# A change to a kernel

A Trainium2 kernel in Tile. Each change is traced through the code before it is run; then its result is given, and at the end why.

## The inputs

From the reference program:

~~~python
kernel_name = 'mk_adj_preln_d2_adj_256_8f8e17'
def setup_inputs(seed: int = 0):
    np.random.seed(seed)
    _w = jnp.asarray
    def _rec_inputs():
        import jax
        import jax.numpy as jnp
        _gk = jax.random.key(seed)
        x = -0.0005207 + 1.001 * jax.random.normal(jax.random.fold_in(_gk, 1), (8, 2048, 256), jnp.float32)
        _w = (1.0 + jnp.arange(2048, dtype=jnp.float32)) ** -0.5
        _w = _w / _w.mean()
        _pij = jnp.clip(0.0078125 * _w[:, None] * _w[None, :], 0.0, 1.0)
        _a = jax.random.uniform(jax.random.fold_in(_gk, 2), (2048, 2048)) < _pij
        adj = _a.astype(jnp.int32)
        return x, adj
    x, adj = _rec_inputs()
    def _L0_gnn_setup():
        import jax, jax.numpy as jnp
        import numpy as np
        import math
        CHUNK = 256
        NUM_HEADS = 4
        EPS = 1e-05
        key = jax.random.key(seed)
        ks = jax.random.split(key, 12)
        B, N, F = (4, 2048, 256)
        x = jax.random.normal(ks[0], (B, N, F), dtype=jnp.float32)
        adj_matrix = jax.random.randint(ks[1], (N, N), 0, 2, dtype=jnp.int32)
        s = 1.0 / math.sqrt(F)
        Wq = jax.random.normal(ks[2], (F, F), dtype=jnp.float32) * s
        bq = jnp.zeros((F,), dtype=jnp.float32)
        Wk = jax.random.normal(ks[3], (F, F), dtype=jnp.float32) * s
        bk = jnp.zeros((F,), dtype=jnp.float32)
        Wv = jax.random.normal(ks[4], (F, F), dtype=jnp.float32) * s
        bv = jnp.zeros((F,), dtype=jnp.float32)
        Wo = jax.random.normal(ks[5], (F, F), dtype=jnp.float32) * s
        bo = jnp.zeros((F,), dtype=jnp.float32)
        gamma = jnp.ones((F,), dtype=jnp.float32)
        beta = jnp.zeros((F,), dtype=jnp.float32)
        return {'x': x, 'adj_matrix': adj_matrix, 'Wq': Wq, 'bq': bq, 'Wk': Wk, 'bk': bk, 'Wv': Wv, 'bv': bv, 'Wo': Wo, 'bo': bo, 'gamma': gamma, 'beta': beta}
    _L0_gnn_all = _L0_gnn_setup()
    _L0_gnn_in = {k: v for k, v in _L0_gnn_all.items() if k in ('Wq', 'bq', 'Wk', 'bk', 'Wv', 'bv', 'Wo', 'bo', 'gamma', 'beta', )}
    del _L0_gnn_all
    def _L1_gnn_setup():
        import jax, jax.numpy as jnp
        import numpy as np
        IN_F = 256
        OUT_F = 256
        ALPHA = 0.01
        NEG_INF = -1000000000.0
        key = jax.random.key(seed)
        k_inp, k_adj, k_W, k_a = jax.random.split(key, 4)
        inp = jax.random.normal(k_inp, (8, 2048, IN_F), dtype=jnp.float32)
        adj = jax.random.randint(k_adj, (2048, 2048), 0, 2, dtype=jnp.int32)
        gain = 1.414
        lim_W = gain * np.sqrt(6.0 / (IN_F + OUT_F))
        W = jax.random.uniform(k_W, (IN_F, OUT_F), minval=-lim_W, maxval=lim_W, dtype=jnp.float32)
        lim_a = gain * np.sqrt(6.0 / (2 * OUT_F + 1))
        a = jax.random.uniform(k_a, (2 * OUT_F, 1), minval=-lim_a, maxval=lim_a, dtype=jnp.float32)
        return {'inp': inp, 'adj': adj, 'W': W, 'a': a}
    _L1_gnn_all = _L1_gnn_setup()
    _L1_gnn_in = {k: v for k, v in _L1_gnn_all.items() if k in ('W', 'a', )}
    del _L1_gnn_all
    return {
        "x": x,
        "adj": adj,
        "L0_gnn_Wq": _L0_gnn_in["Wq"],
        "L0_gnn_bq": _L0_gnn_in["bq"],
        "L0_gnn_Wk": _L0_gnn_in["Wk"],
        "L0_gnn_bk": _L0_gnn_in["bk"],
        "L0_gnn_Wv": _L0_gnn_in["Wv"],
        "L0_gnn_bv": _L0_gnn_in["bv"],
        "L0_gnn_Wo": _L0_gnn_in["Wo"],
        "L0_gnn_bo": _L0_gnn_in["bo"],
        "L0_gnn_gamma": _L0_gnn_in["gamma"],
        "L0_gnn_beta": _L0_gnn_in["beta"],
        "L1_gnn_W": _L1_gnn_in["W"],
        "L1_gnn_a": _L1_gnn_in["a"],
    }
~~~

## The kernel

This version passes the check below.

~~~python
from contextlib import ExitStack
import concourse.bass as bass
import concourse.tile as tile
from concourse import mybir
from concourse.masks import make_identity
from concourse._compat import with_exitstack
F32 = mybir.dt.float32
BF16 = mybir.dt.bfloat16
I32 = mybir.dt.int32
I8 = mybir.dt.int8
AF = mybir.ActivationFunctionType
ALU = mybir.AluOpType
AX = mybir.AxisListType
PSUM = bass.MemoryType.PSUM
P = 128
EPS = 1e-5
HEADS = 4
CHUNK = 256
CLIP = 10.0
SLOPE = 0.01
SHIFT = 30.0
@with_exitstack
def gnn_two_layers(
    ctx: ExitStack,
    tc: tile.TileContext,
    x: bass.AP,
    adj: bass.AP,
    wq: bass.AP,
    bq: bass.AP,
    wk: bass.AP,
    bk: bass.AP,
    wv: bass.AP,
    bv: bass.AP,
    wo: bass.AP,
    bo: bass.AP,
    gamma: bass.AP,
    beta: bass.AP,
    w1: bass.AP,
    a1: bass.AP,
    out: bass.AP,
):
    nc = tc.nc
    B, N, F = x.shape
    FC = F // P
    DH = F // HEADS
    NP = HEADS // 2
    NT = N // P
    NB = 512
    TB = NB // P
    NNB = N // NB
    NCH = N // CHUNK
    KT = CHUNK // P
    SC = float(DH) ** 0.5
    assert F == 256 and DH == 64 and N % NB == 0 and KT == 2
    const = ctx.enter_context(tc.tile_pool(name="const", bufs=1))
    xpool = ctx.enter_context(tc.tile_pool(name="xpool", bufs=2))
    small = ctx.enter_context(tc.tile_pool(name="small", bufs=4))
    ps = ctx.enter_context(tc.tile_pool(name="ps", bufs=2, space=PSUM))
    def ps_s():
        return ps.tile([P, 2, 512], F32, tag="s", name="ps_s")
    def ps_m():
        return ps.tile([P, 512], F32, tag="m", name="ps_m", bufs=4)
    nc.scalar.preload_act_table_set("natural_log_exp_and_others")
    work = ctx.enter_context(tc.tile_pool(name="work", bufs=2, reuse_waits="tile"))
    ident = const.tile([P, P], F32, name="ident")
    make_identity(nc, ident)
    ident_b = const.tile([P, P], BF16, name="ident_b")
    nc.vector.tensor_copy(ident_b, ident)
    neghalf = const.tile([P, TB], F32, name="neghalf")
    nc.gpsimd.memset(neghalf, -0.5)
    negshift = const.tile([P, 1], F32, name="negshift")
    nc.gpsimd.memset(negshift, -SHIFT)
    ones = const.tile([P, DH], F32, name="ones")
    nc.gpsimd.memset(ones, 1.0)
    wqT = const.tile([P, FC, F], F32, name="wqT")
    wkT = const.tile([P, FC, F], F32, name="wkT")
    wvT = const.tile([P, FC, F], F32, name="wvT")
    woT = const.tile([P, FC, F], F32, name="woT")
    w1s = const.tile([P, FC, F + 2], F32, name="w1s")
    bounds = [const.tile([P, NT, NB], I8, name=f"bound{nb}") for nb in range(NNB)]
    lone = const.tile([P, NT], F32, name="lone")
    missing = const.tile([P, NT, 2], F32, name="missing")
    g = const.tile([P, NT, F + 1], F32, name="g")
    nc.gpsimd.memset(g[:, :, F:F + 1], 1.0)
    def row(src):
        return bass.AP(tensor=src.tensor, offset=src.offset, ap=[[0, P], [1, F]])
    def row_bcast(src, name):
        t = const.tile([P, F], F32, name=name)
        nc.sync.dma_start(t, row(src))
        return t
    def column(src, name):
        t = const.tile([P, FC], F32, name=name)
        nc.sync.dma_start(t, src.rearrange("(c p) -> p c", p=P))
        return t
    def load_x(b, nb, tag, bufs):
        t = xpool.tile([P, TB, F], F32, tag=tag, name=tag, bufs=bufs)
        nc.sync.dma_start(t, x[b, nb * NB:(nb + 1) * NB, :].rearrange("(t p) f -> p t f", p=P))
        return t
    def hn_tile(name="hn"):
        return work.tile([P, 2, F], F32, tag="hn", name=name, bufs=5)
    def first(piece):
        piece.first = True
        return piece
    def load_weight(w):
        raw = hn_tile("raw")
        nc.sync.dma_start(raw, w.rearrange("(c p) f -> p c f", p=P))
        return raw
    def turn_weight(raw, wT):
        pt = ps_m()
        for di in range(FC):
            for do in range(FC):
                k = di * FC + do
                nc.tensor.transpose(pt[:, k * P:(k + 1) * P], raw[:, do, di * P:(di + 1) * P], ident)
        nc.vector.tensor_copy(wT.rearrange("p c f -> p (c f)"), pt)
    HALF = N // 2
    def load_rows(t, half):
        rows = xpool.tile([P, HALF], I32, tag="x", name="rows", bufs=NNB)
        nc.sync.dma_start(rows, adj[t * P:(t + 1) * P, half * HALF:(half + 1) * HALF])
        return rows
    def missing_of(rows, t, half):
        z = work.tile([P, HALF], BF16, tag="hn", name="z", bufs=5)
        nc.vector.tensor_scalar(
            z, rows, 0.0, 0.0, op0=ALU.is_equal, op1=ALU.add, accum_out=missing[:, t, half:half + 1]
        )
        return z
    def turn_missing(z):
        pt = ps.tile([P, 8, P], BF16, tag="m", name="ps_z", bufs=4)
        for k in range(8):
            nc.tensor.transpose(pt[:, k, :], z[:, k * P:(k + 1) * P], ident_b)
        return pt
    def keep_bounds(pt, t, half):
        nc.scalar.activation(
            bounds[t // TB][:, half * 8:(half + 1) * 8, (t % TB) * P:(t % TB + 1) * P], pt, AF.Copy,
            scale=-2.0 * CLIP * SC, bias=CLIP * SC,
        )
    def find_lone():
        nc.vector.tensor_reduce(lone, missing, AX.X, ALU.add)
        nc.vector.tensor_scalar(lone, lone, float(N), None, op0=ALU.is_equal)
    def adjacency(t0):
        got = {}
        parts = [(t0 + i, half) for i in range(TB) for half in range(2)]
        def load(i):
            got[i] = load_rows(*parts[i])
        def find(i):
            got[i] = missing_of(got[i], *parts[i])
        def turn(i):
            got[i] = turn_missing(got[i])
        def keep(i):
            keep_bounds(got.pop(i), *parts[i])
        todo = {}
        for i in range(len(parts)):
            for at, piece in ((2 * i - 4, load), (2 * i, find), (2 * i, turn)):
                todo.setdefault(at, []).append(lambda piece=piece, i=i: piece(i))
            todo.setdefault(2 * i + 1, []).append(first(lambda i=i: keep(i)))
        return todo
    def norm_stats(t4, mv, tiles):
        for t in tiles:
            stats = small.tile([P, 6], F32, tag="stats", name="stats")
            nc.vector.bn_stats(stats, t4[:, t, :])
            nc.vector.bn_aggr(mv[:, t, :], stats)
    def norm_power(mv, rn):
        ve = small.tile([P, TB], F32, tag="ve", name="ve", bufs=2)
        nc.vector.tensor_scalar_add(ve, mv[:, :, 1], EPS)
        nc.gpsimd.tensor_tensor(rn[:, 0, :], ve, neghalf, op=ALU.pow)
    def norm_shift(mv, rn):
        nc.vector.scalar_tensor_tensor(
            rn[:, 1, :], mv[:, :, 0], -1.0, rn[:, 0, :], op0=ALU.mult, op1=ALU.mult
        )
    def norm_tiles(tag, bufs):
        mv = small.tile([P, TB, 2], F32, tag="mv", name="mv")
        rn = small.tile([P, 2, TB], F32, tag=tag, name=tag, bufs=bufs)
        return mv, rn
    def normed(t4, rn, t2):
        hn = hn_tile()
        for i in range(2):
            t = 2 * t2 + i
            nc.scalar.activation(
                hn[:, i, :], t4[:, t, :], AF.Relu, bias=rn[:, 1, t:t + 1], scale=rn[:, 0, t:t + 1]
            )
        return hn
    def transposed(hns, c):
        pt = ps_m()
        for t in range(TB):
            nc.tensor.transpose(pt[:, t * P:(t + 1) * P], hns[t // 2][:, t % 2, c * P:(c + 1) * P], ident)
        return pt
    class Projection:
        def __init__(self, b):
            self.b = b
            self.q = self.k = self.v = None
            self.x, self.mv, self.rn, self.hns, self.hT = {}, {}, {}, {}, {}
        def load(self, nb):
            self.x[nb] = load_x(self.b, nb, "xp", 2)
        def stats(self, nb, tiles):
            if tiles[0] == 0:
                self.mv[nb], self.rn[nb] = norm_tiles("krn", 2 * NNB)
            norm_stats(self.x[nb], self.mv[nb], tiles)
            if tiles[-1] == TB - 1:
                norm_power(self.mv[nb], self.rn[nb])
        def shift(self, nb):
            norm_shift(self.mv[nb], self.rn[nb])
        def norm(self, nb, t2):
            self.hns.setdefault(nb, []).append(normed(self.x[nb], self.rn[nb], t2))
        def turn(self, nb, c):
            if c == 0:
                self.hT[nb] = work.tile([P, FC, NB], F32, tag="hT", name="hT")
            pt = transposed(self.hns[nb], c)
            if c == 0:
                nc.vector.tensor_copy(self.hT[nb][:, 0, :], pt)
            else:
                nc.scalar.activation(self.hT[nb][:, 1, :], pt, AF.Copy)
        def tiles(self):
            self.q = [work.tile([P, N], F32, tag=f"q{i}", name=f"q{i}", bufs=1) for i in range(NP)]
            self.k = [work.tile([P, N], F32, tag=f"k{i}", name=f"k{i}", bufs=1) for i in range(NP)]
        def qk(self, nb):
            cols = slice(nb * NB, (nb + 1) * NB)
            for w, b_c, dst in ((wqT, bq_c, self.q), (wkT, bk_c, self.k)):
                for do in range(FC):
                    pp = ps_m()
                    for di in range(FC):
                        nc.tensor.matmul(
                            pp, w[:, di, do * P:(do + 1) * P], self.hT[nb][:, di, :],
                            start=di == 0, stop=di == FC - 1,
                        )
                    nc.scalar.activation(dst[do][:, cols], pp, AF.Identity, bias=b_c[:, do:do + 1])
        def values(self, nb):
            if self.v is None:
                self.v = work.tile([P, NT, F], F32, tag="v", name="v", bufs=1)
            for t2 in range(TB // 2):
                pp = ps_m()
                for i in range(2):
                    t = 2 * t2 + i
                    for di in range(FC):
                        nc.tensor.matmul(
                            pp[:, i * F:(i + 1) * F], self.hT[nb][:, di, t * P:(t + 1) * P], wvT[:, di, :],
                            start=di == 0, stop=di == FC - 1,
                        )
                t0 = nb * TB + 2 * t2
                nc.vector.tensor_tensor(
                    self.v[:, t0:t0 + 2, :], pp.rearrange("p (i f) -> p i f", i=2),
                    bv_r[:, None, :].to_broadcast([P, 2, F]), op=ALU.add,
                )
    class Attention:
        STEPS = [(nb, p, j) for nb in range(NNB) for p in range(NP) for j in range(NCH)]
        def __init__(self, proj):
            self.q, self.k, self.v = proj.q, proj.k, proj.v
            self.es, self.both, self.num, self.rz, self.ctxT = {}, {}, {}, {}, {}
        def front(self, n):
            nb, p, j = self.STEPS[n]
            ss = []
            for kt in range(KT):
                mt = j * KT + kt
                s = ps_s()
                for i in range(2):
                    nc.tensor.matmul(
                        s[:, i, :], self.k[p][i * DH:(i + 1) * DH, mt * P:(mt + 1) * P],
                        self.q[p][i * DH:(i + 1) * DH, nb * NB:(nb + 1) * NB], start=True, stop=True,
                    )
                ss.append(s)
            es = self.es[n] = []
            for kt in range(KT):
                mt = j * KT + kt
                e = work.tile([P, 2, NB], F32, tag="e", name="e", bufs=6)
                nc.vector.scalar_tensor_tensor(
                    e, ss[kt], -CLIP * SC, bounds[nb][:, mt, :][:, None, :].to_broadcast([P, 2, NB]),
                    op0=ALU.max, op1=ALU.min,
                )
                nc.scalar.activation(e, e, AF.Exp, scale=1.0 / SC)
                es.append(e)
            both = self.both[n] = work.tile([P, 2, NB], F32, tag="both", name="both")
            nc.gpsimd.tensor_tensor(both, es[0], es[1], op=ALU.add)
        def back(self, n):
            nb, p, j = self.STEPS[n]
            es, both = self.es.pop(n), self.both.pop(n)
            num = self.num[n] = ps_m()
            for kt in range(KT):
                for i in range(2):
                    h = 2 * p + i
                    nc.tensor.matmul(
                        num[i * DH:(i + 1) * DH, :], self.v[:, j * KT + kt, h * DH:(h + 1) * DH],
                        es[kt][:, i, :], start=kt == 0, stop=kt == KT - 1,
                    )
            total = ps_m()
            for i in range(2):
                nc.tensor.matmul(total[i * DH:(i + 1) * DH, :], ones, both[:, i, :], start=True, stop=True)
            rz = self.rz[n] = work.tile([P, NB], F32, tag="rz", name="rz", bufs=3)
            nc.scalar.activation(rz, total, AF.Ln)
            nc.scalar.activation(rz, rz, AF.Exp, scale=-1.0)
        def close(self, n):
            nb, p, j = self.STEPS[n]
            num, rz = self.num.pop(n), self.rz.pop(n)
            if (p, j) == (0, 0):
                self.ctxT[nb] = work.tile([P, NP, NB], F32, tag="ctx", name="ctxT")
            dst = self.ctxT[nb][:, p, :]
            if j == 0:
                nc.vector.tensor_tensor(dst, num, rz, op=ALU.mult)
            else:
                nc.vector.tensor_tensor(rz, num, rz, op=ALU.mult)
                nc.gpsimd.tensor_tensor(dst, dst, rz, op=ALU.add)
    class Between:
        def __init__(self, nb, proj, attention, sd, sums):
            self.nb, self.proj, self.attention, self.sd, self.sums = nb, proj, attention, sd, sums
            self.hn0, self.pp, self.hns = {}, {}, []
        def load(self):
            self.x4 = load_x(self.proj.b, self.nb, "x", NNB)
        def residual(self, t2):
            self.hn0[t2] = normed(self.x4, self.proj.rn[self.nb], t2)
        def output(self, t2):
            ctxT = self.attention.ctxT[self.nb]
            pp = self.pp[t2] = ps_m()
            for i in range(2):
                t = 2 * t2 + i
                for c in range(FC):
                    nc.tensor.matmul(
                        pp[:, i * F:(i + 1) * F], ctxT[:, c, t * P:(t + 1) * P], woT[:, c, :],
                        start=c == 0, stop=c == FC - 1,
                    )
        def take(self, t2):
            if t2 == 0:
                self.o4 = work.tile([P, TB, F], F32, tag="o4", name="o4", bufs=1)
                self.mv, self.rn = norm_tiles("rn", 4)
            nc.vector.tensor_tensor(
                self.o4[:, 2 * t2:2 * t2 + 2, :], self.pp[t2].rearrange("p (i f) -> p i f", i=2),
                self.hn0[t2], op=ALU.add,
            )
        def bias(self):
            nc.vector.tensor_tensor(
                self.o4, self.o4, bo_r[:, None, :].to_broadcast([P, TB, F]), op=ALU.add
            )
        def stats(self, tiles):
            norm_stats(self.o4, self.mv, tiles)
            if tiles[-1] == TB - 1:
                norm_power(self.mv, self.rn)
        def shift(self):
            norm_shift(self.mv, self.rn)
        def scaled(self):
            for t in range(TB):
                o = self.o4[:, t, :]
                nc.scalar.activation(
                    o, o, AF.Identity, bias=self.rn[:, 1, t:t + 1], scale=self.rn[:, 0, t:t + 1]
                )
        def gamma(self):
            nc.vector.tensor_tensor(
                self.o4, self.o4, gamma_r[:, None, :].to_broadcast([P, TB, F]), op=ALU.mult
            )
        def beta(self):
            nc.vector.tensor_tensor(
                self.o4, self.o4, beta_r[:, None, :].to_broadcast([P, TB, F]), op=ALU.add
            )
        def add(self):
            nc.gpsimd.tensor_tensor(self.x4, self.x4, self.o4, op=ALU.add)
        def stats1(self, tiles):
            if tiles[0] == 0:
                self.mv1, self.rn1 = norm_tiles("rn", 4)
            norm_stats(self.x4, self.mv1, tiles)
            if tiles[-1] == TB - 1:
                norm_power(self.mv1, self.rn1)
        def shift1(self):
            norm_shift(self.mv1, self.rn1)
        def norm1(self, t2):
            self.hns.append(normed(self.x4, self.rn1, t2))
        def turn1(self, c):
            self.pt = transposed(self.hns, c)
        def keep1(self, c):
            if c == 0:
                self.hT = work.tile([P, FC, NB], F32, tag="hT", name="hT")
            nc.scalar.activation(
                self.hT[:, c, :], self.pt, AF.Copy, accum_out=self.sums[:, self.nb, c:c + 1]
            )
        def values(self, t):
            pp = self.pp[t] = ps_m()
            for di in range(FC):
                nc.tensor.matmul(
                    pp[:, 0:F + 2], self.hT[:, di, t * P:(t + 1) * P], w1s[:, di, :],
                    start=di == 0, stop=di == FC - 1,
                )
        def keep(self, t):
            pp = self.pp[t]
            at = self.nb * TB + t
            nc.scalar.activation(g[:, at, 0:F], pp[:, 0:F], AF.Copy)
            nc.vector.tensor_copy(self.sd[:, :, at], pp[:, F:F + 2])
        def beside(self):
            return {
                0: [self.load],
                2: [lambda: self.residual(0), lambda: self.output(0)],
                3: [lambda: self.take(0), lambda: self.residual(1), lambda: self.output(1)],
                4: [lambda: self.take(1)],
                5: [self.bias],
                6: [lambda: self.stats(range(0, 2))],
                7: [lambda: self.stats(range(2, 4))],
                8: [self.shift, self.scaled],
                9: [self.gamma],
                10: [self.beta, self.add],
                11: [lambda: self.stats1(range(0, 2))],
                12: [lambda: self.stats1(range(2, 4))],
                13: [self.shift1, lambda: self.norm1(0), lambda: self.norm1(1)],
                14: [lambda: self.turn1(0)],
                15: [lambda: self.keep1(0), lambda: self.turn1(1)],
                16: [lambda: self.keep1(1), lambda: self.values(0)],
                17: [lambda: self.keep(0), lambda: self.values(1)],
                18: [lambda: self.keep(1), lambda: self.values(2)],
                19: [lambda: self.keep(2), lambda: self.values(3)],
                20: [lambda: self.keep(3)],
            }
    class Layer1:
        def __init__(self, b, xs, sd, sums):
            self.b, self.xs, self.sd, self.sums = b, xs, sd, sums
            self.src = {}
        def mean(self):
            hsum = small.tile([P, FC], F32, tag="hsum", name="hsum", bufs=1)
            nc.vector.tensor_reduce(hsum, self.sums.rearrange("p n c -> p c n"), AX.X, ALU.add)
            pm = ps_m()[:, 0:F]
            for c in range(FC):
                nc.tensor.matmul(
                    pm, hsum[:, c:c + 1].to_broadcast([P, P]), w1s[:, c, 0:F], start=c == 0, stop=c == FC - 1
                )
            self.average = work.tile([P, F], F32, tag="mean", name="mean", bufs=1)
            nc.scalar.activation(self.average, pm, AF.Relu, scale=1.0 / N)
        def targets(self):
            self.cd = small.tile([P, 2, NT], F32, tag="cd", name="cd", bufs=2)
            nc.scalar.activation(self.cd[:, 0, :], self.sd[:, 1, :], AF.Exp)
            nc.scalar.activation(self.cd[:, 1, :], self.sd[:, 1, :], AF.Exp, scale=SLOPE, bias=negshift)
        def sources(self, nb):
            pt = ps_m() if nb < 2 or nb % 2 else ps_s()[:, 0, :]
            for i in range(TB):
                t = TB * nb + i
                nc.tensor.transpose(
                    pt[:, i * P:(i + 1) * P], self.sd[:, 0, t:t + 1].to_broadcast([P, P]), ident
                )
            self.src[nb] = work.tile([P, NB], F32, tag="hn", name="src", bufs=5)
            nc.scalar.activation(self.src[nb], pt, AF.Exp, scale=1.0 - SLOPE, bias=negshift)
        def weights(self, nb, j2):
            w = work.tile([P, 2, NB], F32, tag="e", name="w", bufs=6)
            for i in range(2):
                j = 2 * j2 + i
                nc.vector.tensor_scalar(
                    w[:, i, :], self.src[nb], self.cd[:, 0, j:j + 1], self.cd[:, 1, j:j + 1],
                    op0=ALU.mult, op1=ALU.max,
                )
            nc.vector.scalar_tensor_tensor(
                w, bounds[nb][:, 2 * j2:2 * j2 + 2, :], 0.0, w, op0=ALU.is_gt, op1=ALU.mult
            )
            return w
        def accumulators(self, nb):
            if nb % 2 == 0:
                return [a[:, i, :] for a in (ps_s(), ps_s()) for i in range(2)]
            return [ps_m() for _ in range(TB)]
        def products(self, accs, w, j2):
            for i in range(2):
                j = 2 * j2 + i
                for t in range(TB):
                    nc.tensor.matmul(
                        accs[t][:, 0:F + 1], w[:, i, t * P:(t + 1) * P], g[:, j, :],
                        start=j == 0, stop=j == NT - 1,
                    )
        def finish(self, nb, accs):
            x4 = self.xs[nb]
            for t in range(TB):
                acc = accs[t]
                rz = small.tile([P, 1], F32, tag="rz1", name="rz1")
                nc.vector.tensor_scalar(rz, acc[:, F:F + 1], 1e-37, None, op0=ALU.max)
                nc.vector.reciprocal(rz, rz)
                r = work.tile([P, F], F32, tag="r", name="r")
                nc.scalar.activation(r, acc[:, 0:F], AF.Relu, scale=rz)
                nc.vector.scalar_tensor_tensor(
                    r, self.average, lone[:, nb * TB + t:nb * TB + t + 1], r, op0=ALU.mult, op1=ALU.add
                )
                nc.gpsimd.tensor_tensor(x4[:, t, :], x4[:, t, :], r, op=ALU.add)
            nc.sync.dma_start(out[self.b, nb * NB:(nb + 1) * NB, :].rearrange("(t p) f -> p t f", p=P), x4)
    E = mybir.EngineType
    ctx.enter_context(tc.manual_schedule(engines={E.PE, E.DVE, E.Activation, E.Pool}))
    STEPS = len(Attention.STEPS)
    PER = STEPS // NNB
    proj = Projection(0)
    raws = {}
    proj.load(0)
    for name, w in (("q", wq), ("k", wk), ("v", wv)):
        raws[name] = load_weight(w)
    bq_c = column(bq, "bq_c")
    bk_c = column(bk, "bk_c")
    bv_r = row_bcast(bv, "bv_r")
    proj.load(1)
    nearest = [(t, half) for t in range(TB) for half in range(2)]
    rows = {i: load_rows(*nearest[i]) for i in range(4)}
    proj.stats(0, range(TB))
    for name, wT in (("q", wqT), ("k", wkT), ("v", wvT)):
        turn_weight(raws[name], wT)
    proj.shift(0)
    proj.norm(0, 0)
    proj.norm(0, 1)
    proj.turn(0, 0)
    proj.turn(0, 1)
    proj.tiles()
    bo_r = row_bcast(bo, "bo_r")
    gamma_r = row_bcast(gamma, "gamma_r")
    beta_r = row_bcast(beta, "beta_r")
    for nb in range(NNB):
        if nb + 1 < NNB:
            proj.stats(nb + 1, range(TB))
            proj.shift(nb + 1)
            proj.norm(nb + 1, 0)
            proj.norm(nb + 1, 1)
        for i in (2 * nb, 2 * nb + 1):
            pt = turn_missing(missing_of(rows.pop(i), *nearest[i]))
            keep_bounds(pt, *nearest[i])
            if i + 4 < len(nearest):
                rows[i + 4] = load_rows(*nearest[i + 4])
        proj.qk(nb)
        if nb + 1 < NNB:
            proj.turn(nb + 1, 0)
            proj.turn(nb + 1, 1)
        if nb + 2 < NNB:
            proj.load(nb + 2)
        proj.values(nb)
    def layer1_weight():
        nc.sync.dma_start(w1s[:, :, 0:F], w1.rearrange("(c p) f -> p c f", p=P))
    def layer1_vector(i):
        a_r = work.tile([P, F], F32, tag="r", name="a_r")
        nc.sync.dma_start(a_r, row(a1[i * F:(i + 1) * F, 0]))
        prod = hn_tile("prod")
        for c in range(FC):
            nc.vector.scalar_tensor_tensor(
                prod[:, c, :], w1s[:, c, 0:F], 1.0, a_r, op0=ALU.mult, op1=ALU.mult,
                accum_out=w1s[:, c, F + i:F + i + 1],
            )
    once = {
        1: [lambda: raws.update(o=load_weight(wo)), layer1_weight],
        4: [lambda: turn_weight(raws["o"], woT)],
        5: [lambda: layer1_vector(0)],
        6: [lambda: layer1_vector(1)],
        NNB * PER - PER: [find_lone],
    }
    for nb in range(1, NNB):
        for at, pieces in adjacency(nb * TB).items():
            once.setdefault(max((nb - 1) * PER + at, 0), []).extend(pieces)
    for piece in once.pop(0):
        piece()
    att = Attention(proj)
    att.front(0)
    for b in range(B):
        sd = small.tile([P, 2, NT], F32, tag="sd", name="sd", bufs=2)
        sums = small.tile([P, NNB, FC], F32, tag="sums", name="sums", bufs=2)
        blocks = [Between(nb, proj, att, sd, sums) for nb in range(NNB)]
        last = blocks[NNB - 1]
        ahead = Projection(b + 1) if b + 1 < B else None
        todo = {}
        def at(n, *pieces):
            todo.setdefault(n, []).extend(pieces)
        for nb in range(NNB - 1):
            for n, pieces in blocks[nb].beside().items():
                at((nb + 1) * PER + n, *pieces)
        if b == 0:
            for n, pieces in once.items():
                at(n, *pieces)
        at(STEPS - 6, last.load)
        at(STEPS, lambda: last.residual(0), lambda: last.residual(1))
        if ahead:
            for nb in range(NNB):
                start = 2 + PER * nb - (nb > 0)
                if nb == 0:
                    ahead.load(0)
                else:
                    at(start - 8, lambda nb=nb: ahead.load(nb))
                at(start, lambda nb=nb: ahead.stats(nb, range(0, 2)))
                at(start + 1, lambda nb=nb: ahead.stats(nb, range(2, 4)))
                at(start + 2, lambda nb=nb: ahead.shift(nb))
            at(STEPS - 11, lambda: ahead.load(0))
            at(STEPS - 10, lambda: ahead.load(1))
            at(STEPS - 5, lambda: ahead.norm(0, 0))
            at(STEPS - 4, lambda: ahead.norm(0, 1))
            at(STEPS - 3, lambda: ahead.turn(0, 0))
            at(STEPS - 2, lambda: ahead.turn(0, 1))
        for n in range(1, STEPS + 1):
            pieces = todo.pop(n, [])
            for piece in pieces:
                if hasattr(piece, "first"):
                    piece()
            if n < STEPS:
                att.front(n)
            att.back(n - 1)
            if n >= 2:
                att.close(n - 2)
            for piece in pieces:
                if not hasattr(piece, "first"):
                    piece()
        late = [piece for n in sorted(todo) for piece in todo[n]]
        def some(k):
            for _ in range(min(k, len(late))):
                late.pop(0)()
        att.close(STEPS - 1)
        if ahead:
            ahead.norm(1, 0)
            ahead.norm(1, 1)
            ahead.tiles()
            some(2)
            ahead.qk(0)
        some(2)
        last.output(0)
        last.output(1)
        last.take(0)
        last.take(1)
        last.bias()
        last.stats(range(TB))
        some(2)
        if ahead:
            ahead.load(2)
            ahead.turn(1, 0)
            ahead.turn(1, 1)
            ahead.values(0)
        last.shift()
        last.scaled()
        last.gamma()
        last.beta()
        last.add()
        some(len(late))
        if ahead:
            ahead.norm(2, 0)
            ahead.norm(2, 1)
            ahead.load(3)
            ahead.qk(1)
        last.stats1(range(TB))
        last.shift1()
        if ahead:
            ahead.turn(2, 0)
            ahead.turn(2, 1)
            ahead.values(1)
        last.norm1(0)
        last.norm1(1)
        if ahead:
            ahead.norm(3, 0)
            ahead.norm(3, 1)
            ahead.qk(2)
        last.turn1(0)
        last.keep1(0)
        last.turn1(1)
        last.keep1(1)
        if ahead:
            ahead.values(2)
            ahead.turn(3, 0)
            ahead.turn(3, 1)
        for t in range(TB):
            last.values(t)
            last.keep(t)
        one = Layer1(b, [blk.x4 for blk in blocks], sd, sums)
        if ahead:
            ahead.qk(3)
        one.targets()
        one.sources(0)
        one.sources(1)
        if ahead:
            ahead.values(3)
        one.mean()
        pieces = [(nb, j2) for nb in range(NNB) for j2 in range(NT // 2)]
        ws, accs, done = {}, {}, None
        for i in range(2):
            ws[i] = one.weights(*pieces[i])
        for i, (nb, j2) in enumerate(pieces):
            if i + 2 < len(pieces):
                ws[i + 2] = one.weights(*pieces[i + 2])
            if j2 == 0:
                accs[nb] = one.accumulators(nb)
            if j2 == 2 and nb + 1 < NNB and nb + 1 not in one.src:
                one.sources(nb + 1)
            one.products(accs[nb], ws.pop(i), j2)
            if j2 == 1 and nb > 0:
                one.finish(nb - 1, accs.pop(nb - 1))
            if ahead and i == len(pieces) - 3:
                proj = ahead
                att = Attention(proj)
                att.front(0)
        one.finish(NNB - 1, accs.pop(NNB - 1))
_INS = [
    "x", "adj", "L0_gnn_Wq", "L0_gnn_bq", "L0_gnn_Wk", "L0_gnn_bk", "L0_gnn_Wv", "L0_gnn_bv",
    "L0_gnn_Wo", "L0_gnn_bo", "L0_gnn_gamma", "L0_gnn_beta", "L1_gnn_W", "L1_gnn_a",
]
def kernel(**inputs):
    import numpy as _np
    import concourse.bacc as _bacc
    import concourse.tile as _tile
    from concourse import mybir as _mybir
    from concourse.bass_utils import run_bass_kernel_spmd as _run
    nc = _bacc.Bacc("TRN2", target_bir_lowering=False, num_devices=1)
    arrays, args = {}, []
    for name in _INS:
        a = _np.ascontiguousarray(inputs[name])
        arrays[f"in_{name}_dram"] = a
        args.append(nc.dram_tensor(f"in_{name}_dram", a.shape, _mybir.dt.from_np(a.dtype), kind="ExternalInput").ap())
    shape = tuple(arrays["in_x_dram"].shape)
    args.append(nc.dram_tensor("out_0_dram", shape, F32, kind="ExternalOutput").ap())
    with _tile.TileContext(nc) as tc:
        gnn_two_layers(tc, *args)
    r = _run(nc, [arrays], core_ids=[0])
    return r.results[0]["out_0_dram"]
~~~

## The check

Each version is built for the chip and then run in the instruction-level simulator with its race detector on. The run must end, and the outputs must be finite and agree with the reference within bounds. A version can fail by a data race, a semaphore race, a deadlock, NaN or inf, wrong values, a read of memory that it has not written, or a refusal by the build. The simulator fills memory that was never written with NaN and refuses most reads of bytes that still belong to an earlier tile. Tile gives a tile its slot at its first write; tiles of one tag take their slots in the order in which the code first writes them, while other ready work may be reordered; a deadlock over slots is found when the kernel is built. The race detector takes semaphore waits and drains, with what follows from them, as order. Queue order serves between TensorE's matmuls and transposes, except in the row-tile case below; on another engine it does not order a compute instruction's write after an earlier compute instruction's read, whatever the distance. It also counts as data races, when nothing orders them, two engines on one PSUM bank and 32-partition quadrant, reads included; two matmuls from different row tiles of one tiling mode into one bank and quadrant; and two Pool instructions in which different Q7 cores both read or both write the same 16 partitions, the cores being counted from each operand's start partition. A wait on an engine's compute instruction covers its earlier compute instructions. Most reads of SBUF or PSUM bytes last written under another tensor's name are refused, padding included.

## Change 1, to the kernel above

~~~diff
--- before.py
+++ after.py
@@ -58,8 +58,17 @@
     ps = ctx.enter_context(tc.tile_pool(name="ps", bufs=2, space=PSUM))
     def ps_s():
         return ps.tile([P, 2, 512], F32, tag="s", name="ps_s")
+    def ps_n():
+        return ps.tile([P, 512], F32, tag="n", name="ps_n")
+    def ps_t():
+        return ps.tile([P, 512], F32, tag="t", name="ps_t")
+    turn_about = [False, 0]
     def ps_m():
-        return ps.tile([P, 512], F32, tag="m", name="ps_m", bufs=4)
+        if turn_about[0]:
+            turn_about[1] += 1
+            if turn_about[1] % 2:
+                return ps_n()
+        return ps_t()
     nc.scalar.preload_act_table_set("natural_log_exp_and_others")
     work = ctx.enter_context(tc.tile_pool(name="work", bufs=2, reuse_waits="tile"))
     ident = const.tile([P, P], F32, name="ident")
@@ -124,7 +133,7 @@
         )
         return z
     def turn_missing(z):
-        pt = ps.tile([P, 8, P], BF16, tag="m", name="ps_z", bufs=4)
+        pt = ps.tile([P, 8, P], BF16, tag="t", name="ps_z")
         for k in range(8):
             nc.tensor.transpose(pt[:, k, :], z[:, k * P:(k + 1) * P], ident_b)
         return pt
@@ -243,59 +252,118 @@
         STEPS = [(nb, p, j) for nb in range(NNB) for p in range(NP) for j in range(NCH)]
         def __init__(self, proj):
             self.q, self.k, self.v = proj.q, proj.k, proj.v
-            self.es, self.both, self.num, self.rz, self.ctxT = {}, {}, {}, {}, {}
-        def front(self, n):
+            self.s, self.e, self.both, self.num, self.total, self.rz, self.ctxT = ({} for _ in range(7))
+        def logits(self, n, i, kt):
             nb, p, j = self.STEPS[n]
-            ss = []
-            for kt in range(KT):
-                mt = j * KT + kt
-                s = ps_s()
+            rows = slice(i * DH, (i + 1) * DH)
+            for c in range(2):
+                at = (j * KT + kt) * P + c * DH
+                nc.tensor.matmul(
+                    self.s[n][i][c * DH:(c + 1) * DH, kt, :], self.k[p][rows, at:at + DH],
+                    self.q[p][rows, nb * NB:(nb + 1) * NB], start=True, stop=True,
+                )
+        def values(self, n, half, kt, start=False, stop=False):
+            nb, p, j = self.STEPS[n]
+            rows = slice(half * DH, (half + 1) * DH)
+            for i in range(2):
+                h = 2 * p + i
+                nc.tensor.matmul(
+                    self.num[n][i * DH:(i + 1) * DH, :], self.v[rows, j * KT + kt, h * DH:(h + 1) * DH],
+                    self.e[n][rows, i * KT + kt, :], start=start, stop=stop,
+                )
+        def sums(self, n, half, start=False, stop=False):
+            rows = slice(half * DH, (half + 1) * DH)
+            for i in range(2):
+                nc.tensor.matmul(
+                    self.total[n][i * DH:(i + 1) * DH, :], ones[rows, :], self.both[n][rows, i, :],
+                    start=start, stop=stop,
+                )
+        def products(self, n, m):
+            if n is not None:
+                self.s[n] = [ps_s() for _ in range(2)]
+            if m is not None:
+                self.num[m] = ps_n()
+            if n is not None and m is not None:
+                self.logits(n, 0, 0)
+                self.values(m, 1, 0, start=True)
+                self.logits(n, 0, 1)
+                self.values(m, 1, 1)
+                self.total[m] = ps_t()
+                self.sums(m, 0, start=True)
+                self.logits(n, 1, 0)
+                self.values(m, 0, 0)
+                self.logits(n, 1, 1)
+                self.values(m, 0, 1, stop=True)
+                self.sums(m, 1, stop=True)
+            elif n is not None:
+                for kt in range(KT):
+                    for i in range(2):
+                        self.logits(n, i, kt)
+            elif m is not None:
+                nb, p, j = self.STEPS[m]
+                for kt in range(KT):
+                    for i in range(2):
+                        h = 2 * p + i
+                        nc.tensor.matmul(
+                            self.num[m][i * DH:(i + 1) * DH, :],
+                            self.v[:, j * KT + kt, h * DH:(h + 1) * DH], self.e[m][:, i * KT + kt, :],
+                            start=kt == 0, stop=kt == KT - 1,
+                        )
+                self.total[m] = ps_t()
                 for i in range(2):
                     nc.tensor.matmul(
-                        s[:, i, :], self.k[p][i * DH:(i + 1) * DH, mt * P:(mt + 1) * P],
-                        self.q[p][i * DH:(i + 1) * DH, nb * NB:(nb + 1) * NB], start=True, stop=True,
+                        self.total[m][i * DH:(i + 1) * DH, :], ones, self.both[m][:, i, :],
+                        start=True, stop=True,
                     )
-                ss.append(s)
-            es = self.es[n] = []
-            for kt in range(KT):
-                mt = j * KT + kt
-                e = work.tile([P, 2, NB], F32, tag="e", name="e", bufs=6)
-                nc.vector.scalar_tensor_tensor(
-                    e, ss[kt], -CLIP * SC, bounds[nb][:, mt, :][:, None, :].to_broadcast([P, 2, NB]),
-                    op0=ALU.max, op1=ALU.min,
-                )
-                nc.scalar.activation(e, e, AF.Exp, scale=1.0 / SC)
-                es.append(e)
-            both = self.both[n] = work.tile([P, 2, NB], F32, tag="both", name="both")
-            nc.gpsimd.tensor_tensor(both, es[0], es[1], op=ALU.add)
-        def back(self, n):
+        def exponentials(self, n, i):
             nb, p, j = self.STEPS[n]
-            es, both = self.es.pop(n), self.both.pop(n)
-            num = self.num[n] = ps_m()
-            for kt in range(KT):
-                for i in range(2):
-                    h = 2 * p + i
-                    nc.tensor.matmul(
-                        num[i * DH:(i + 1) * DH, :], self.v[:, j * KT + kt, h * DH:(h + 1) * DH],
-                        es[kt][:, i, :], start=kt == 0, stop=kt == KT - 1,
-                    )
-            total = ps_m()
-            for i in range(2):
-                nc.tensor.matmul(total[i * DH:(i + 1) * DH, :], ones, both[:, i, :], start=True, stop=True)
+            if i == 0:
+                self.e[n] = work.tile([P, 2 * KT, NB], F32, tag="e", name="e", bufs=3)
+            e = self.e[n][:, i * KT:(i + 1) * KT, :]
+            nc.vector.scalar_tensor_tensor(
+                e, self.s[n][i], -CLIP * SC, bounds[nb][:, j * KT:(j + 1) * KT, :], op0=ALU.max, op1=ALU.min
+            )
+            nc.scalar.activation(e, e, AF.Exp, scale=1.0 / SC)
+        def add(self, n):
+            self.both[n] = work.tile([P, 2, NB], F32, tag="both", name="both")
+            e = self.e[n].rearrange("p (i k) q -> p k i q", k=KT)
+            nc.gpsimd.tensor_tensor(self.both[n], e[:, 0], e[:, 1], op=ALU.add)
+        def invert(self, n):
             rz = self.rz[n] = work.tile([P, NB], F32, tag="rz", name="rz", bufs=3)
-            nc.scalar.activation(rz, total, AF.Ln)
+            nc.scalar.activation(rz, self.total.pop(n), AF.Ln)
             nc.scalar.activation(rz, rz, AF.Exp, scale=-1.0)
-        def close(self, n):
+            del self.e[n], self.both[n]
+        def scale(self, n):
             nb, p, j = self.STEPS[n]
-            num, rz = self.num.pop(n), self.rz.pop(n)
+            num, rz = self.num.pop(n), self.rz[n]
             if (p, j) == (0, 0):
                 self.ctxT[nb] = work.tile([P, NP, NB], F32, tag="ctx", name="ctxT")
-            dst = self.ctxT[nb][:, p, :]
-            if j == 0:
-                nc.vector.tensor_tensor(dst, num, rz, op=ALU.mult)
-            else:
-                nc.vector.tensor_tensor(rz, num, rz, op=ALU.mult)
+            dst = self.ctxT[nb][:, p, :] if j == 0 else rz
+            nc.vector.tensor_tensor(dst, num, rz, op=ALU.mult)
+        def gather(self, n):
+            nb, p, j = self.STEPS[n]
+            rz = self.rz.pop(n)
+            if j > 0:
+                dst = self.ctxT[nb][:, p, :]
                 nc.gpsimd.tensor_tensor(dst, dst, rz, op=ALU.add)
+        def period(self, n):
+            steps = len(self.STEPS)
+            front = n if n < steps else None
+            back = n - 2 if 0 <= n - 2 < steps else None
+            close = n - 3 if 0 <= n - 3 < steps else None
+            self.products(front, back)
+            if close is not None:
+                self.scale(close)
+            if front is not None:
+                self.exponentials(front, 0)
+            if 0 <= n - 1 < steps:
+                self.add(n - 1)
+            if back is not None:
+                self.invert(back)
+            if front is not None:
+                self.exponentials(front, 1)
+            if close is not None:
+                self.gather(close)
     class Between:
         def __init__(self, nb, proj, attention, sd, sums):
             self.nb, self.proj, self.attention, self.sd, self.sums = nb, proj, attention, sd, sums
@@ -381,25 +449,25 @@
         def beside(self):
             return {
                 0: [self.load],
-                2: [lambda: self.residual(0), lambda: self.output(0)],
-                3: [lambda: self.take(0), lambda: self.residual(1), lambda: self.output(1)],
-                4: [lambda: self.take(1)],
-                5: [self.bias],
-                6: [lambda: self.stats(range(0, 2))],
-                7: [lambda: self.stats(range(2, 4))],
-                8: [self.shift, self.scaled],
-                9: [self.gamma],
-                10: [self.beta, self.add],
-                11: [lambda: self.stats1(range(0, 2))],
-                12: [lambda: self.stats1(range(2, 4))],
-                13: [self.shift1, lambda: self.norm1(0), lambda: self.norm1(1)],
-                14: [lambda: self.turn1(0)],
-                15: [lambda: self.keep1(0), lambda: self.turn1(1)],
-                16: [lambda: self.keep1(1), lambda: self.values(0)],
-                17: [lambda: self.keep(0), lambda: self.values(1)],
-                18: [lambda: self.keep(1), lambda: self.values(2)],
-                19: [lambda: self.keep(2), lambda: self.values(3)],
-                20: [lambda: self.keep(3)],
+                3: [lambda: self.residual(0), lambda: self.output(0)],
+                4: [lambda: self.take(0), lambda: self.residual(1), lambda: self.output(1)],
+                5: [lambda: self.take(1)],
+                6: [self.bias],
+                7: [lambda: self.stats(range(0, 2))],
+                8: [lambda: self.stats(range(2, 4))],
+                9: [self.shift, self.scaled],
+                10: [self.gamma],
+                11: [self.beta, self.add],
+                12: [lambda: self.stats1(range(0, 2))],
+                13: [lambda: self.stats1(range(2, 4))],
+                14: [self.shift1, lambda: self.norm1(0), lambda: self.norm1(1)],
+                15: [lambda: self.turn1(0)],
+                16: [lambda: self.keep1(0), lambda: self.turn1(1)],
+                17: [lambda: self.keep1(1), lambda: self.values(0)],
+                18: [lambda: self.keep(0), lambda: self.values(1)],
+                19: [lambda: self.keep(1), lambda: self.values(2)],
+                20: [lambda: self.keep(2), lambda: self.values(3)],
+                21: [lambda: self.keep(3)],
             }
     class Layer1:
         def __init__(self, b, xs, sd, sums):
@@ -428,25 +496,27 @@
                 )
             self.src[nb] = work.tile([P, NB], F32, tag="hn", name="src", bufs=5)
             nc.scalar.activation(self.src[nb], pt, AF.Exp, scale=1.0 - SLOPE, bias=negshift)
-        def weights(self, nb, j2):
-            w = work.tile([P, 2, NB], F32, tag="e", name="w", bufs=6)
-            for i in range(2):
-                j = 2 * j2 + i
+        def weights(self, nb, j4):
+            w = work.tile([P, 4, NB], F32, tag="e", name="w", bufs=3)
+            for i in range(4):
+                j = 4 * j4 + i
                 nc.vector.tensor_scalar(
                     w[:, i, :], self.src[nb], self.cd[:, 0, j:j + 1], self.cd[:, 1, j:j + 1],
                     op0=ALU.mult, op1=ALU.max,
                 )
-            nc.vector.scalar_tensor_tensor(
-                w, bounds[nb][:, 2 * j2:2 * j2 + 2, :], 0.0, w, op0=ALU.is_gt, op1=ALU.mult
-            )
+                if i % 2:
+                    two = w[:, i - 1:i + 1, :]
+                    nc.vector.scalar_tensor_tensor(
+                        two, bounds[nb][:, j - 1:j + 1, :], 0.0, two, op0=ALU.is_gt, op1=ALU.mult
+                    )
             return w
         def accumulators(self, nb):
             if nb % 2 == 0:
                 return [a[:, i, :] for a in (ps_s(), ps_s()) for i in range(2)]
-            return [ps_m() for _ in range(TB)]
-        def products(self, accs, w, j2):
-            for i in range(2):
-                j = 2 * j2 + i
+            return [ps_n(), ps_t(), ps_n(), ps_t()]
+        def products(self, accs, w, j4):
+            for i in range(4):
+                j = 4 * j4 + i
                 for t in range(TB):
                     nc.tensor.matmul(
                         accs[t][:, 0:F + 1], w[:, i, t * P:(t + 1) * P], g[:, j, :],
@@ -471,6 +541,7 @@
     STEPS = len(Attention.STEPS)
     PER = STEPS // NNB
     proj = Projection(0)
+    turn_about[0] = True
     raws = {}
     proj.load(0)
     for name, w in (("q", wq), ("k", wk), ("v", wv)):
@@ -535,7 +606,8 @@
     for piece in once.pop(0):
         piece()
     att = Attention(proj)
-    att.front(0)
+    att.period(0)
+    att.period(1)
     for b in range(B):
         sd = small.tile([P, 2, NT], F32, tag="sd", name="sd", bufs=2)
         sums = small.tile([P, NNB, FC], F32, tag="sums", name="sums", bufs=2)
@@ -569,16 +641,18 @@
             at(STEPS - 4, lambda: ahead.norm(0, 1))
             at(STEPS - 3, lambda: ahead.turn(0, 0))
             at(STEPS - 2, lambda: ahead.turn(0, 1))
-        for n in range(1, STEPS + 1):
+            at(STEPS, ahead.tiles, lambda: ahead.norm(1, 0), lambda: ahead.norm(1, 1), lambda: ahead.qk(0))
+        turn_about[0] = False
+        for n in sorted(todo):
+            if n < 2:
+                for piece in todo.pop(n):
+                    piece()
+        for n in range(2, STEPS + 2):
             pieces = todo.pop(n, [])
             for piece in pieces:
                 if hasattr(piece, "first"):
                     piece()
-            if n < STEPS:
-                att.front(n)
-            att.back(n - 1)
-            if n >= 2:
-                att.close(n - 2)
+            att.period(n)
             for piece in pieces:
                 if not hasattr(piece, "first"):
                     piece()
@@ -586,13 +660,8 @@
         def some(k):
             for _ in range(min(k, len(late))):
                 late.pop(0)()
-        att.close(STEPS - 1)
-        if ahead:
-            ahead.norm(1, 0)
-            ahead.norm(1, 1)
-            ahead.tiles()
-            some(2)
-            ahead.qk(0)
+        turn_about[0] = True
+        att.period(STEPS + 2)
         some(2)
         last.output(0)
         last.output(1)
@@ -649,24 +718,24 @@
         if ahead:
             ahead.values(3)
         one.mean()
-        pieces = [(nb, j2) for nb in range(NNB) for j2 in range(NT // 2)]
-        ws, accs, done = {}, {}, None
-        for i in range(2):
-            ws[i] = one.weights(*pieces[i])
-        for i, (nb, j2) in enumerate(pieces):
-            if i + 2 < len(pieces):
-                ws[i + 2] = one.weights(*pieces[i + 2])
-            if j2 == 0:
+        pieces = [(nb, j4) for nb in range(NNB) for j4 in range(NT // 4)]
+        ws, accs = {0: one.weights(0, 0)}, {}
+        for i, (nb, j4) in enumerate(pieces):
+            if i + 1 < len(pieces):
+                ws[i + 1] = one.weights(*pieces[i + 1])
+            if j4 == 0:
                 accs[nb] = one.accumulators(nb)
-            if j2 == 2 and nb + 1 < NNB and nb + 1 not in one.src:
+            if j4 == 1 and nb + 1 < NNB and nb + 1 not in one.src:
                 one.sources(nb + 1)
-            one.products(accs[nb], ws.pop(i), j2)
-            if j2 == 1 and nb > 0:
+            one.products(accs[nb], ws.pop(i), j4)
+            if j4 == 0 and nb > 0:
                 one.finish(nb - 1, accs.pop(nb - 1))
             if ahead and i == len(pieces) - 3:
                 proj = ahead
                 att = Attention(proj)
-                att.front(0)
+                att.period(0)
+            if ahead and i == len(pieces) - 2:
+                att.period(1)
         one.finish(NNB - 1, accs.pop(NNB - 1))
 _INS = [
     "x", "adj", "L0_gnn_Wq", "L0_gnn_bq", "L0_gnn_Wk", "L0_gnn_bk", "L0_gnn_Wv", "L0_gnn_bv",
~~~

### Trace

1. The hunks, in order.
   - PSUM: tag "m" (4 slots) becomes "n" (2) and "t" (2), and `ps_m` alternates between them under `turn_about`. `ps_z` moves to "t".
   - `Attention` is rewritten. Logits become two 64-row by 64-column matmuls per head and kt. `values` and `sums` contract 64 partitions at a time. `e` becomes [P,4,NB] with 3 slots.
   - `beside` moves one step later from entry 2 on.
   - `weights` covers four j, with 3 slots of tag "e". The odd accumulators are n,t,n,t.
   - The driver calls `period(n)`, with `period(0)` and `period(1)` ahead of the loop and `period(STEPS+2)` in the tail. `ahead.tiles` and `qk(0)` move to STEPS.
   - Layer 1 loops over 16 pieces.

2. PSUM space. Tag "s" is 2 x 4 KiB = 4 banks, "n" is 2 banks and "t" is 2 banks. That makes 8 of 8. `ps_z` is 8*128*2 = 2048 bytes, one bank. SBUF: `e` was 6 x 4 KiB and is now 3 x 8 KiB, unchanged at 24 KiB. Space closes.

3. Indices. N=2048 gives NCH=8, NP=2, PER=16, STEPS=64. `logits(n,i,kt)` at j=7, kt=1, c=1 has at = 15*128+64 = 1984, ending at 2048. Key row c*64+r lands on partition c*64+r of `s[n][i][:,kt,:]`, matching `bounds[nb][:, 2j+kt, :]`. The mask operand is [P,2,NB], as are `s` and `e`. `add` rearranges "p (i k) q -> p k i q", so `e[:,0]` and `e[:,1]` are kt 0 and 1 with heads kept in order. GpSimd reads SBUF only there. Values agree with the old formula.

4. Can slots of "e" deadlock? Period n writes e[n] after `products` has read e[n-2]. The third slot belonged to e[n-3], last read by `products` in period n-1. At the layer boundary the order is w13, w14, e0, w15, e1: w15 takes w13's slot after products(13), and e1 takes w14's slot after products(14). Both users precede. No cycle.

5. Can "n" or "t" deadlock? Period n writes num[n-2] while num[n-3] is still unscaled: two slots, and `scale` frees num[n-3] directly after. In "t", a held `pp` or `pt` from `beside` takes one slot and total takes the other until `invert`. A `ps_z` turned at one step is evacuated by its `first` piece before the next period, so in the worst step total finds one slot free. In layer 1, odd accumulators take all four banks while `sources(2)` uses "s", freed by finish(0); `sources(3)` uses "n" or "t" after finish(1). These close.

6. Do the logits from the two row groups share a bank? For i=0 the operands start at partition 0, for i=1 at partition 64: two row tiles. They write `s[n][0]` and `s[n][1]`, separate tiles of two banks each, and slot order makes i=0 and i=1 keep their slots between consecutive steps. The two c pieces use one row tile with different columns and disjoint output quadrants. These stay apart.

7. Do the `values` matmuls share a bank across row groups? The lines, in a normal period such as n=2, m=0:
   `self.values(m, 1, 0, start=True)`, `self.values(m, 1, 1)`, then `self.sums(m, 0, start=True)`, `self.logits(n, 1, 0)`, `self.values(m, 0, 0)`.
   Inside, `rows = slice(half * DH, (half + 1) * DH)` selects `self.v[rows, ...]` and `self.e[n][rows, ...]`. Half 1 contracts partitions 64-127, half 0 contracts 0-63. Both write `self.num[n][i * DH:(i + 1) * DH, :]`. For i=0 that is partitions 0-63, quadrants 0 and 1, of one bank of tag "n". Both are 64 by 64 tiles, the same tiling mode. So two different row tiles write one bank and quadrant.

8. Does anything order values(m,1,1) before values(m,0,0)? Tile gives two TensorE instructions only their queue order. The Trainium skill's PSUM page says different row tiles cannot access one PSUM bank at the same time and that software must synchronize them; measured overlap raises a collision or gives wrong sums.
   The waits in between, one by one. `logits(n,1,0)` waits for VectorE's read of `s[n-1][1]`, done in period n-1 after logits(n-1,1,1), so it covers no matmul of period n. `sums(m,0)` waits for the Pool add writing `both[m]`, for ScalarE's `Ln` on an older total or another evacuation of a "t" slot; each of those follows TensorE work from before this period's values. `values(m,0,0)` reads e[m], finished by ScalarE in period m. None of these producers waited on values(m,1,1). No drain stands there.

9. Does the logits matmul between them help? `logits(n,1,0)` is on row tile 1, behind values(m,1,1) on that same tile. From it to values(m,0,0), on row tile 0, the step again crosses row tiles with queue order only. In practice the distance may keep them from overlapping on the array, but under the check queue order does not serve across row tiles of one tiling mode in one bank and quadrant.

10. The same for totals. `self.sums(m, 0, start=True)` reads partitions 0-63 and `self.sums(m, 1, stop=True)` reads 64-127; both write `self.total[m]` in the same bank and quadrants. The last values(m,0,1) and a logits pair lie between, with no wait on sums(m,0). It occurs from period 2 through 63 in every batch. The tail periods with front None use K=128 and do not cross tiles, which does not cover the others.

11. Accumulation itself is in order: in `num`, start clears the bits of each quadrant pair at half 1, and half 0 adds; in `total` it is the reverse. Numerically the simulator would find the right sum, and `Ln` sees a positive total, so NaN or wrong values are not expected first.

12. Weighing. Slots, space, shapes and the layer 1 regrouping close. The fault is the accumulation of one bank and quadrant from row tile 64 and then row tile 0 in `num`, and the reverse in `total`, with no wait between them. It is present on every schedule in period 2. The forecast is a data race reported on PSUM; the remaining doubt is whether the detector treats the intervening matmuls as order.

Verdict before the run: it fails with a data race (chance of passing: 23 in 100).

### Result

The version deadlocked.

~~~text
DeadlockException: Deadlock detected!
Tile rows_2280 (needed by I-2281, InstDMACopy from kernel.py::127) is waiting for a slot of tag 'x' of pool 'xpool' (bufs=4); all of that tag's slots are held by rows_2051, rows_2154, x_1248, x_2038.
Tile xp_3128 (needed by I-3129, InstDMACopy from kernel.py::106) is waiting for a slot of tag 'xp' (without tag= or offset=, a tile's tag is its name) of pool 'xpool' (bufs=2); all of that tag's slots are held by xp_2515, xp_3089.
Tile ps_t_2227 (needed by I-2228, InstMatmult from kernel.py::277) is waiting for a slot of tag 't' of pool 'ps' (bufs=2); all of that tag's slots are held by ps_t_2204, ps_t_2210.
If the tiles on a line above must be live at the same time, raise bufs= for their tag or give some of them another tag.
  line 758, in kernel: with _tile.TileContext(nc) as tc:
~~~

## Trying a fix

The `sums` matmul of period 36 (I-2228) needs a "t" slot for `total`. By recount, ps_t_2204 is block 0's `values(2)` and ps_t_2210 is block 1's `output(0)`, both issued after period 35. Their readers, `keep(2)` and `take(0)`, stand after period 36. The rows and xp lines follow from that. Four "m" slots held this overlap; two "t" slots cannot, and step 5 counted only one holder. Early `keep` cures it without more banks, also at 36, where `values(3)`, `output(1)` and `ps_z` meet, and at 52. The tail lost one `some(2)`, so `turn(1, 0)` wants an "hT" slot before block 2's `values(3)` frees it: `some(4)`. Steps 7 and 10's row-tile writes remain behind the deadlock; contraction over 128 partitions removes them.

~~~diff
--- before.py
+++ after.py
@@ -263,20 +263,4 @@
                     self.q[p][rows, nb * NB:(nb + 1) * NB], start=True, stop=True,
                 )
-        def values(self, n, half, kt, start=False, stop=False):
-            nb, p, j = self.STEPS[n]
-            rows = slice(half * DH, (half + 1) * DH)
-            for i in range(2):
-                h = 2 * p + i
-                nc.tensor.matmul(
-                    self.num[n][i * DH:(i + 1) * DH, :], self.v[rows, j * KT + kt, h * DH:(h + 1) * DH],
-                    self.e[n][rows, i * KT + kt, :], start=start, stop=stop,
-                )
-        def sums(self, n, half, start=False, stop=False):
-            rows = slice(half * DH, (half + 1) * DH)
-            for i in range(2):
-                nc.tensor.matmul(
-                    self.total[n][i * DH:(i + 1) * DH, :], ones[rows, :], self.both[n][rows, i, :],
-                    start=start, stop=stop,
-                )
         def products(self, n, m):
             if n is not None:
@@ -284,21 +268,9 @@
             if m is not None:
                 self.num[m] = ps_n()
-            if n is not None and m is not None:
-                self.logits(n, 0, 0)
-                self.values(m, 1, 0, start=True)
-                self.logits(n, 0, 1)
-                self.values(m, 1, 1)
-                self.total[m] = ps_t()
-                self.sums(m, 0, start=True)
-                self.logits(n, 1, 0)
-                self.values(m, 0, 0)
-                self.logits(n, 1, 1)
-                self.values(m, 0, 1, stop=True)
-                self.sums(m, 1, stop=True)
-            elif n is not None:
+            if n is not None:
                 for kt in range(KT):
                     for i in range(2):
                         self.logits(n, i, kt)
-            elif m is not None:
+            if m is not None:
                 nb, p, j = self.STEPS[m]
                 for kt in range(KT):
@@ -466,7 +438,6 @@
                 17: [lambda: self.keep1(1), lambda: self.values(0)],
                 18: [lambda: self.keep(0), lambda: self.values(1)],
-                19: [lambda: self.keep(1), lambda: self.values(2)],
-                20: [lambda: self.keep(2), lambda: self.values(3)],
-                21: [lambda: self.keep(3)],
+                19: [lambda: self.keep(1), lambda: self.values(2), lambda: self.keep(2)],
+                20: [lambda: self.values(3), lambda: self.keep(3)],
             }
     class Layer1:
@@ -663,5 +634,5 @@
         turn_about[0] = True
         att.period(STEPS + 2)
-        some(2)
+        some(4)
         last.output(0)
         last.output(1)
~~~

No period that claims a `total` now starts with more than one "t" slot held once the `first` pieces have run, so `total` finds the other. At 36 `values(3)` leaves its slot before `output(1)` and `ps_z` take theirs. In the tail six late pieces, `values(3)` among them, precede `turn(1, 0)`. `num` and `total` are each written by full-height matmuls; the two logits row tiles keep separate banks. No memory is added. The remaining risk is a slot or race in layer 1. Chance of passing: 84 in 100.

The patched version passed the check.

The run confirms that the patched version builds without the deadlock and passes; it was not run on a chip. It cures the slot fault by emptying `values(2)` and `values(3)` in their own steps, giving up that one-step delay. No run tested `some(4)` or the early keeps alone. The patch also issues `logits(n, 1, 0)` and `logits(n, 1, 1)` ahead of `total`; by the queues, that order alone would not make room for `values(3)`, `output(1)` and `ps_z` together. No run showed the row-tile race that the full-height products are meant to remove. Full-height products give up the half-height interleaving with logits.

## Why change 1 failed

The deciding rule comes from the code: two slots under a fixed engine order, with both releases queued behind work that needs the third claim. Before the change "m" had four slots. `close(n - 2)` needed nothing from the new `total`, so VectorE could free the older `num` while TensorE waited, and the two held pieces fitted.

On a chip. The build stops while the instructions are being ordered, so no program exists and nothing reaches a chip.

The trace in hindsight. Step 5 went wrong: "a held `pp` or `pt` from `beside` takes one slot and total takes the other until `invert`." It assumed that only one block's `beside` holds a slot at a time. The placement `at((nb + 1) * PER + n, *pieces)`, with PER = 16 and entries up to 21, makes neighbouring blocks overlap: 16+19 and 32+3 are both 35. Its conclusion, "in the worst step total finds one slot free", is therefore false at period 36. Step 12 repeated the error with "Slots", and forecast a data race where the build found a deadlock.

No step followed the "hT" slots through the tail, where one `some(2)` fewer stands ahead of `ahead.turn(1, 0)`.

Step 10's list of what lies between the two sums is incomplete; there are two logits groups and two values groups, `logits(n,1,0)`, `values(m,0,0)`, `logits(n,1,1)` and `values(m,0,1)`.

The race between row tiles in steps 7 to 10 follows from the PSUM page of the Trainium skill and the check's rules, but no run showed it: the build stopped first, and the patched version contracts `num` and `total` over 128 partitions.

To carry over. When a change splits or shrinks a slot tag under a fixed engine order, list for each step every claim on that tag by all overlapping schedules. Where the claims outnumber the slots, check that at least one release does not wait, directly or through its engine's queue, on the claim that needs its slot.
